# A change to a kernel

A Trainium2 kernel in raw Bass. Each change is traced through the code before it is run; then its result is given, and at the end why.

## The inputs

The reference program's inputs, by name, type and shape:

~~~text
x: float32 [64, 64, 128]
ctx_512: float32 [64, 64, 64]
itok_BxS2xS_0_7: int32 [64, 64, 64]
L0_attn_Wq: float32 [128, 128]
L0_attn_bq: float32 [128]
L0_attn_Wk: float32 [128, 128]
L0_attn_bk: float32 [128]
L0_attn_Wv: float32 [128, 128]
L0_attn_bv: float32 [128]
L0_attn_Wbeta: float32 [16, 128]
L0_attn_bbeta: float32 [16]
L0_attn_Wo: float32 [128, 128]
L0_attn_bo: float32 [128]
L0_attn_wq_conv: float32 [128, 4]
L0_attn_bq_conv: float32 [128]
L0_attn_wk_conv: float32 [128, 4]
L0_attn_bk_conv: float32 [128]
L0_attn_wv_conv: float32 [128, 4]
L0_attn_bv_conv: float32 [128]
L0_attn_norm_w: float32 [8]
L0_xattn_proj_in: float32 [8, 256, 128]
L0_xattn_proj_out: float32 [8, 128, 256]
L0_ffn_ln1_w: float32 [128]
L0_ffn_ln1_b: float32 [128]
L0_ffn_ln2_w: float32 [128]
L0_ffn_ln2_b: float32 [128]
L0_ffn_w_qkv: float32 [128, 384]
L0_ffn_b_qkv: float32 [384]
L0_ffn_w_o: float32 [128, 128]
L0_ffn_b_o: float32 [128]
L0_ffn_w_gate: float32 [128, 8]
L0_ffn_w1: float32 [8, 128, 512]
L0_ffn_b1: float32 [8, 512]
L0_ffn_w2: float32 [8, 512, 128]
L0_ffn_b2: float32 [8, 128]
~~~

## The kernel

This version passes the check below. Parts that the changes do not touch are left out, as marked.

~~~python
from contextlib import ExitStack
import concourse.bass as bass
from concourse import mybir
F32 = mybir.dt.float32
F32R = mybir.dt.float32r
I32 = mybir.dt.int32
ALU = mybir.AluOpType
ACT = mybir.ActivationFunctionType
AX = mybir.AxisListType
P = 128
B, S, D = 64, 64, 128
NTOK = B * S
H, HD = 16, 8
TAPS = 4
GT = 512
G = NTOK // GT
GB = GT // S
TILES = GT // P
# ... lines 19 to 25 left out
NE, FH = 8, 512
FC = FH // P
# ... lines 28 to 37 left out
def done(g):
    return g + (1 + CREDIT)
def free2(g):
    return g + 1
# ... lines 42 to 44 left out
    return bass.AP(tensor=t.tensor, offset=offset, ap=[list(d) for d in dims])
# ... lines 46 to 49 left out
        def sem(name):
            return whole.enter_context(nc.semaphore(name))
# ... lines 52 to 79 left out
            w["stored"] = [sem(f"kq_stored{c}") for c in range(NCH)]
# ... lines 81 to 90 left out
            return dump_tok(nc, w["x1"], out, sem)
# ... lines 92 to 95 left out
            return dump_tok(nc, w["x2"], out, sem)
# ... lines 97 to 103 left out
            return dump_tok(nc, w["x1"], out, sem)
# ... lines 105 to 120 left out
def weights_stage(nc, a, w, sem):
    raw_in, col_in, made, set_up, turned, moved_even, moved_odd, folded = (
        sem(n) for n in ("raw_in", "col_in", "made", "set_up", "turned", "moved_even", "moved_odd", "folded"))
    with ExitStack() as ctx:
# ... lines 125 to 128 left out
        NT = 4 + XE * XC * 2
# ... lines 130 to 164 left out
        def _(pool):
            ident, headsel = w["ident"], w["headsel"]
# ... lines 167 to 178 left out
        def _(pe):
            pe.wait_ge(set_up, 3)
            pe.wait_ge(raw_in, 7 * 16)
            for b in range(NT // 4):
                if b >= 2:
                    pe.wait_ge(moved_odd if b % 2 else moved_even, b // 2)
                for i in range(4):
                    t = 4 * b + i - 4
                    if b == 0:
                        src = raw[:, i, :]
                    elif t < XE * XC:
                        src = raw_pin[:, t, :]
                    else:
                        t -= XE * XC
                        src = raw_pout[:, t // XC, (t % XC) * P:(t % XC + 1) * P]
                    last = nc.tensor.transpose(bank[b % 2][:, i, :], src, w["ident"][:])
                last.then_inc(turned, 1)
            nc.tensor.transpose(bank_b[:], raw_b[:], w["ident"][0:H, 0:H]).then_inc(turned, 1)
# ... lines 197 to 213 left out
def all_groups(eng, group):
    group(0, 0)
    with eng.Fori(0, (G - 2) // 2) as it:
        group(it * 2 + 1, 1)
        group(it * 2 + 2, 0)
    group(G - 1, 1)
def first(g):
    return isinstance(g, int) and g == 0
def final(g):
    return isinstance(g, int) and g == G - 1
def last_two(g):
    return isinstance(g, int) and g >= G - 2
def project_stage(nc, a, w, sem):
# ... lines 227 to 233 left out
    with ExitStack() as ctx:
        def mem(name, shape):
            return [ctx.enter_context(nc.sbuf_tensor(f"{name}{i}", shape, F32)) for i in range(2)]
# ... lines 237 to 265 left out
                    last = nc.tensor.transpose(ps_t[j][:, i * P:(i + 1) * P], xs[j][:, i, :], w["ident"][:])
                last.then_inc(x_turned, 1)
            def group(g, j):
                pe.wait_ge(xT_ready, g + 1)
                for i in range(4):
                    if i < 3:
                        pe.wait_ge(first_tap, g * 3 + (i + 1))
                    elif not first(g):
                        pe.wait_ge(beta_ready, g)
                    lhsT = w["wT"][:, i, :] if i < 3 else w["wbT"][:].rearrange("p h d -> p (h d)")
                    nc.tensor.matmul(ps_p[i][:].rearrange("p b s -> p (b s)"), lhsT, xT[j][:],
                                     start=True, stop=True).then_inc(proj_done, 1)
                if not final(g):
                    turn(g + 1, 1 - j)
# ... lines 280 to 282 left out
        def _(act):
# ... lines 284 to 289 left out
            def group(g, j):
                for i in range(3):
# ... lines 292 to 294 left out
                    nc.scalar.activation(pad[j][:, i, :, TAPS - 1:PAD], ps_p[i][:], ACT.Identity,
                                         bias=cols[:, i:i + 1]).then_inc(padded, 1)
                    nc.scalar.activation(conv[j][:, i, :, :], ps_p[i][:], ACT.Identity,
                                         bias=cols[:, C_FOLD + i:C_FOLD + i + 1],
# ... lines 299 to 302 left out
                nc.scalar.activation(cols_of(w["bT"], g), ps_p[3][:], ACT.Sigmoid,
                                     bias=cols[:, C_BETA:C_BETA + 1]).then_inc(beta_ready, 1)
# ... lines 305 to 338 left out
def scale_stage(nc, a, w, scr, sem):
# ... lines 340 to 345 left out
    with ExitStack() as ctx:
        def mem(name, shape):
            return [ctx.enter_context(nc.sbuf_tensor(f"sc_{name}{i}", shape, F32)) for i in range(2)]
# ... lines 349 to 369 left out
        def _(act):
            for t, name in ((w["pick_w"], "ctx_512"), (w["pick_e"], "itok_BxS2xS_0_7")):
                for b2 in range(2):
                    src = dram_ap(a[name], b2 * XK * S, [[S, XK], [2 * XK * S, B // 2], [1, S]])
# ... lines 374 to 380 left out
            def group(c, j):
                act.wait_ge(summed, c + 1)
                nc.scalar.activation(norm[j][:], ps_n[j][:, 0:NN], ACT.Sqrt).then_inc(rooted, 1)
                if not final(c):
                    squares(c + 1, 1 - j)
                act.wait_ge(inverted, c + 1)
                if not isinstance(c, int) or c >= 2:
                    act.wait_ge(turned, c - 1)
                nc.scalar.activation(rexp[j][:], norm[j][:].unsqueeze(2).to_broadcast([P, NN, HD]), ACT.Identity
                                     ).then_inc(spread, 1)
# ... lines 391 to 404 left out
            def group(c, j):
                if not final(c):
                    add_squares(c + 1, 1 - j)
                pe.wait_ge(spread, c + 1)
                if not isinstance(c, int) or c >= 2:
                    pe.wait_ge(rb_ready, c - 1)
                    pe.wait_ge(q_scaled, c - 1)
                for i in range(2):
                    for n in range(TILES):
                        o = (i * TILES + n) * H
                        last = nc.tensor.transpose(ps_r[j][:, i, n * P:(n + 1) * P],
                                                   rexp[j][:, o:o + H, :].rearrange("p h d -> p (h d)"), w["ident"][:])
                last.then_inc(turned, 1)
# ... lines 418 to 421 left out
            def group(c, j):
                pool.wait_ge(rb_ready, c + 1)
                if not isinstance(c, int):
                    carry_pool(nc, w, j)
                nc.gpsimd.tensor_tensor(chunk(vT, c), chunk(vT, c), rb[j][:], ALU.mult).then_inc(v_scaled, 1)
# ... lines 427 to 443 left out
            def group(c, j):
                invert(c, j)
                if not first(c):
                    scale(c - 1, 1 - j)
            all_groups(dve, group)
            scale(NCH - 1, 1)
def load_replicated(sp, w, scr, column, cb):
    for t, name in ((w["krep"], "k_scr"), (w["qrep"], "q_scr")):
        for i in range(HD):
            src = dram_ap(scr[name], column + i * NTOK, [[HD * NTOK, H], [0, HD], [1, CH * B]])
            sp.dma_start(t[cb][:, i, :, :].rearrange("p t b -> p (t b)"), src).then_inc(w["kq_in"][cb], 16)
def delta_stage(nc, a, w, scr, sem):
# ... lines 456 to 467 left out
    with ExitStack() as ctx:
        def mem(name, shape, n=2, dt=F32):
            return [ctx.enter_context(nc.sbuf_tensor(f"{name}{i}", shape, dt)) for i in range(n)]
# ... lines 471 to 495 left out
        def _(act):
# ... lines 497 to 513 left out
            for n in range(NIT * XE):
                turn, e = n // XE, n % XE
                part = pick_e[:, turn * PT:(turn + 1) * PT, :].rearrange("p n s -> p (n s)")
# ... lines 517 to 528 left out
        def _(pool):
# ... lines 530 to 538 left out
            for t in range(S):
# ... lines 540 to 547 left out
                if t % 2:
                    e, turn = t // 2 % XE, t // TURN
                    part = pick_w[:, turn * PT:(turn + 1) * PT, :].rearrange("p n s -> p (n s)")
# ... lines 551 to 596 left out
                        last = nc.tensor.matmul(ps_o[hc % 2][:, 0:HC * B], w["ident"][:],
                                                qs[hc % 2][:, i, :, :].rearrange("p t b -> p (t b)"),
                                                start=(i == 0), stop=(i == HD - 1))
# ... lines 600 to 608 left out
def carry_pool(nc, w, place=0):
    nc.gpsimd.tensor_tensor(w["idle_pool"][:, place:place + 1], w["halfpow"][:, 0:1], w["halfpow"][:, 0:1], ALU.mult)
class LayerNorm:
    def __init__(self, nc, ctx, sem, w, name):
        self.nc, self.w = nc, w
        self.stats, self.mean, self.var, self.rstd = (
            [ctx.enter_context(nc.sbuf_tensor(f"{name}_{what}{i}", [P, TILES, n], F32)) for i in range(2)]
            for what, n in (("stats", 6), ("mean", 2), ("var", 1), ("rstd", 1)))
        self.stats_done, self.mean_done, self.var_done, self.rstd_done = w["ln_sems"]
        self.before = G * w["ln_stages"]
        w["ln_stages"] += 1
    def moments(self, dve, y, j, g):
        for n in range(TILES):
            last = self.nc.vector.bn_stats(self.stats[j][:, n, :], y[:, n, :])
        last.then_inc(self.stats_done, 1)
        dve.wait_ge(self.stats_done, g + (1 + self.before))
        carry_dve(self.nc, self.w)
        for n in range(TILES):
            last = self.nc.vector.bn_aggr(self.mean[j][:, n, :], self.stats[j][:, n, :])
        last.then_inc(self.mean_done, 1)
        dve.wait_ge(self.mean_done, g + (1 + self.before))
        self.nc.vector.tensor_scalar(self.var[j][:], self.mean[j][:, :, 1:2], LN_EPS, None, ALU.add
                                     ).then_inc(self.var_done, 1)
    def root(self, pool, halfpow, j, g):
        pool.wait_ge(self.var_done, g + (1 + self.before))
        self.nc.gpsimd.tensor_tensor(self.rstd[j][:].rearrange("p n o -> p (n o)"),
                                     self.var[j][:].rearrange("p n o -> p (n o)"), halfpow[:, 0:TILES],
                                     ALU.pow).then_inc(self.rstd_done, 1)
    def normalise(self, dve, y, dst, j, g):
        dve.wait_ge(self.rstd_done, g + (1 + self.before))
        for n in range(TILES):
            last = self.nc.vector.tensor_scalar(dst[:, n, :], y[:, n, :], self.mean[j][:, n, 0:1],
                                                self.rstd[j][:, n, :], ALU.subtract, ALU.mult)
        return last
def group_tiles(t, g):
    return t[:, bass.ds(g * TILES, TILES), :]
def group_cols(t, g):
    return t[:, bass.ds(g * GT, GT)]
def mix_in_stage(nc, a, w, sem):
    x_in = [sem("mi_x_in0"), sem("mi_x_in1")]
    (squared, summed, rooted, inverted, spread, turned, normed, projected, biased, added, x1_ready, x1_turned, x1T_ready, x1_kept) = (
        sem("mi_" + n) for n in (
            "squared", "summed", "rooted", "inverted", "spread", "turned", "normed", "projected", "biased", "added", "x1_ready",
            "x1_turned", "x1T_ready", "x1_kept"))
    x = a["x"].rearrange("b s d -> (b s) d")
    cols = w["cols"]
    with ExitStack() as ctx:
        def mem(name, shape):
            return [ctx.enter_context(nc.sbuf_tensor(f"mi_{name}{i}", shape, F32)) for i in range(2)]
        def bank(name, shape):
            return [ctx.enter_context(nc.psum_tensor(f"mi_{name}{i}", shape, F32)) for i in range(2)]
# ... lines 660 to 665 left out
        x1 = mem("x1", [P, TILES, D])
        ps_s = bank("ps_s", [P, 512])
        ps_r, = [ctx.enter_context(nc.psum_tensor("mi_ps_r", [P, GB, S], F32))]
        ps_y = bank("ps_y", [P, TILES, D])
        ps_t, = [ctx.enter_context(nc.psum_tensor("mi_ps_t", [P, TILES, P], F32))]
        ln = LayerNorm(nc, ctx, sem, w, "mi_ln")
# ... lines 672 to 687 left out
        def _(act):
# ... lines 689 to 692 left out
            def root(x, j):
                act.wait_ge(summed, x + 1)
                nc.scalar.activation(rms[j][:], ps_s[j][:, 0:TILES * H], ACT.Sqrt, bias=cols[:, C_EPS:C_EPS + 1],
                                     scale=1.0 / HD).then_inc(rooted, 1)
# ... lines 697 to 700 left out
            def group(g, j):
                if not final(g):
                    repeat(g + 1, 1 - j)
                if not last_two(g):
                    squares(g + 2, j)
                    root(g + 2, j)
                act.wait_ge(x1_turned, done(g))
                nc.scalar.activation(group_cols(w["x1T"], g), ps_t[:].rearrange("p n d -> p (n d)"), ACT.Identity
                                     ).then_inc(x1T_ready, 1)
# ... lines 710 to 748 left out
            def group(g, j):
                if not final(g):
                    turn_norms(g + 1, 1 - j)
                if not last_two(g):
                    add_squares(g + 2, j)
                if not final(g):
                    project(g + 1, 1 - j)
                pe.wait_ge(x1_ready, g + 1)
                pe.wait_ge(x1T_ready, g + 1)
                for n in range(TILES):
                    last = nc.tensor.transpose(ps_t[:, n, :], x1[j][:, n, :], w["ident"][:])
                last.then_inc(x1_turned, 1)
# ... lines 761 to 807 left out
            def group(g, j):
                if not final(g):
                    add_bias(g + 1, 1 - j)
                ln.root(pool, w["halfpow"], j, g)
                pool.wait_ge(x1_ready, g + 1)
                if not isinstance(g, int):
                    carry_pool(nc, w)
                nc.gpsimd.tensor_copy(group_tiles(w["x1"], g), x1[j][:]).then_inc(x1_kept, 1)
# ... lines 816 to 818 left out
def xattn_stage(nc, w, scr, sem):
    gates_in = [sem("xa_gates_in0"), sem("xa_gates_in1")]
    NJ = XE * XC
    NB = 4
    NS = 8
    LAG = 4
    COPY_AT, TURN_AT, ADD_AT, NORM_AT = 5, 7, 9, 13
# ... lines 826 to 831 left out
    with ExitStack() as ctx:
        def mem(name, shape, n=2, dt=F32):
            return [ctx.enter_context(nc.sbuf_tensor(f"xa_{name}{i}", shape, dt)) for i in range(n)]
        def bank(name, shape, n):
            return [ctx.enter_context(nc.psum_tensor(f"xa_{name}{i}", shape, F32)) for i in range(n)]
# ... lines 837 to 843 left out
        ps_h = bank("ps_h", [P, GT], NB)
        ps_o = bank("ps_o", [P, GT], 2)
        ps_t, = bank("ps_t", [P, TILES, D], 1)
        ln = LayerNorm(nc, ctx, sem, w, "xa_ln")
# ... lines 848 to 857 left out
        def _(sp):
            sp.wait_ge(w["gates_stored"], w["all_gates"])
            def load(g, j):
                src = dram_ap(scr["gate_scr"], g * GT, [[0, P], [NTOK, XE], [1, GT]])
# ... lines 862 to 880 left out
                    last = nc.tensor.transpose(ps_t[:, n, :], oT[j][:, n * P:(n + 1) * P], w["ident"][:])
# ... lines 882 to 919 left out
            def group(g, j):
                for m in range(NJ):
                    act.wait_ge(relued, g * NJ + (m + 1))
                    wait(act, used, g * NJ + (m + 1 - NS))
                    nc.scalar.activation(hid_hi[m % NS][:], hid[m % NB][:], ACT.Identity).then_inc(high, 1)
                    if m == COPY_AT and not first(g):
                        copy_sum(g - 1, 1 - j)
                    if m == NEXT_AT and not final(g):
                        split_x(g + 1, 1 - j)
# ... lines 929 to 936 left out
        def _(dve):
            def add(x, j):
                dve.wait_ge(turned, done(x))
                nc.vector.tensor_tensor(y[j][:], group_tiles(w["x1"], x), ps_t[:], ALU.add).then_inc(added, 1)
                dve.wait_ge(added, x + 1)
                ln.moments(dve, y[j], j, x)
            def normalise(x, j):
                ln.normalise(dve, y[j], group_tiles(w["x2"], x), j, x).then_inc(x2_ready, 1)
                dve.wait_ge(x2_ready, x + 1)
                if not isinstance(x, int):
                    carry_dve(nc, w)
                for n in range(TILES):
                    t = bass.ds(x * TILES + n, 1)
                    last = nc.vector.bn_stats(w["stats"][:, t, :].rearrange("p n s -> p (n s)"),
                                              w["x2"][:, t, :].rearrange("p n d -> p (n d)"))
                last.then_inc(stats_done, 1)
# ... lines 953 to 968 left out
            for b in range(NJ // 4):
                part = slice(4 * b, 4 * b + 4)
# ... lines 971 to 977 left out
        def _(pool):
# ... lines 979 to 984 left out
            def group(g, j):
                for m in range(NJ):
                    if m % NB != BY_DVE:
                        pool.wait_ge(high, g * NJ + (m + 1))
                        nc.gpsimd.tensor_tensor(hid_lo[m % NS][:], hid[m % NB][:], hid_hi[m % NS][:].bitcast(F32),
                                                ALU.subtract).then_inc(low_pool, 1)
                    if m == ADD_AT + 1 and not first(g):
                        ln.root(pool, w["halfpow"], 1 - j, g - 1)
                    if m == NEXT_AT + 1 and not final(g):
                        split_x(g + 1, 1 - j)
            split_x(0, 0)
            for b in range(NJ // 4):
                part = slice(4 * b, 4 * b + 4)
                pool.wait_ge(w_high, 2 * b + 2)
                nc.gpsimd.tensor_tensor(pout_lo[:, part, :], w["poutT"][:, part, :], pout_hi[:, part, :].bitcast(F32),
                                        ALU.subtract).then_inc(pout_split, 1)
            all_groups(pool, group)
            ln.root(pool, w["halfpow"], 1, G - 1)
def attend_stage(nc, a, w, sem):
# ... lines 1004 to 1006 left out
    NPR = GB // 2
    AHEAD = 2
    NW = 11
    NT = NTOK // P
# ... lines 1011 to 1020 left out
    with ExitStack() as ctx:
        def mem(name, shape, n=2):
            return [ctx.enter_context(nc.sbuf_tensor(f"at_{name}{i}", shape, F32)) for i in range(n)]
        def bank(name, shape, n):
            return [ctx.enter_context(nc.psum_tensor(f"at_{name}{i}", shape, F32)) for i in range(n)]
# ... lines 1026 to 1049 left out
        h2T = mem("h2T", [P, GT])
# ... lines 1051 to 1061 left out
        def _(sp):
            sp.dma_start(wqkv[:].rearrange("p a d -> p (a d)"), a["L0_ffn_w_qkv"]).then_inc(weights_in, 16)
            for half in range(2):
                for b2 in range(2):
                    src = dram_ap(a["L0_ffn_w_o"], half * HD * D, [[2 * HD * D, H // 2], [D, HD], [1, D]])
                    sp.dma_start(wo[b2 * 64:(b2 + 1) * 64, half, :], src).then_inc(weights_in, 16)
                    src = dram_ap(a["L0_ffn_b_qkv"], 2 * D + half * HD, [[2 * HD, H // 2], [1, HD], [1, 1]])
                    sp.dma_start(bv[b2 * 64:(b2 + 1) * 64, half:half + 1], src).then_inc(weights_in, 16)
            sp.dma_start(wg[:], a["L0_ffn_w_gate"]).then_inc(weights_in, 16)
            sp.dma_start(bo[:], dram_ap(a["L0_ffn_b_o"], 0, [[0, P], [1, D]])).then_inc(weights_in, 16)
# ... lines 1072 to 1077 left out
            sp.wait_ge(w["experts_in"], NE * 32)
        @block.gpsimd
        def _(pool):
# ... lines 1081 to 1088 left out
            def output(x, j):
                ln2.root(pool, w["halfpow"], j, x)
                pool.wait_ge(h_ready, done(x))
                if not isinstance(x, int):
                    carry_pool(nc, w, 0)
                nc.gpsimd.tensor_tensor(group_tiles(w["x1"], x), h[j][:], group_tiles(w["x2"], x), ALU.add
                                        ).then_inc(summed, 1)
                pool.wait_ge(h2_ready, done(x))
                if not isinstance(x, int):
                    carry_pool(nc, w, 1)
                nc.gpsimd.tensor_copy(group_cols(w["h2T"], x), h2T[j][:]).then_inc(h2_kept, 1)
# ... lines 1100 to 1104 left out
            def group(g, j):
                if not final(g):
                    twin(g + 1)
                if not isinstance(g, int) or g >= 2:
                    pool.wait_ge(h_ready, free2(g))
                    carry_pool(nc, w, 2)
                nc.gpsimd.tensor_tensor(xb[j][:], group_tiles(w["x2"], g),
                                        bo[:].unsqueeze(1).to_broadcast([P, TILES, D]), ALU.add).then_inc(x2_biased, 1)
                if not first(g):
                    output(g - 1, 1 - j)
# ... lines 1115 to 1120 left out
        def _(pe):
# ... lines 1122 to 1130 left out
                    last = nc.tensor.transpose(tiles_m[:, n, :], xh[j][:, n, :], w["ident"][:])
# ... lines 1132 to 1195 left out
                    last = nc.tensor.transpose(tiles_m[:, n, :], hh[j][:, n, :], w["ident"][:])
                last.then_inc(hh_turned, 1)
            def route(x, j):
                pe.wait_ge(h2_ready, done(x))
# ... lines 1200 to 1253 left out
        def _(act):
            act.sem_inc(p_copied, CREDIT)
            act.sem_inc(logits_ready, CREDIT)
            act.wait_ge(moments, 2)
# ... lines 1258 to 1265 left out
            def read_k(x, j):
                act.wait_ge(k_proj, x + 1)
                for r in range(RG):
                    rows = slice(32 * r, 32 * r + 32)
                    last = nc.scalar.activation(kx[j][rows, :, r, :], batches_m[rows], ACT.Identity,
                                                bias=cols[rows, C_QKV + 1:C_QKV + 2])
                last.then_inc(k_read, 1)
            def read_v(x, j, half):
                act.wait_ge(v_proj, x * 2 + (half + 1))
                for r2 in range(2):
                    rows = slice(r2 * S, (r2 + 1) * S)
                    src = ps_m[rows, :].rearrange("p (n x y d) -> p n x y d", x=2, y=4, d=HD)[:, :, r2, :, :]
# ... lines 1278 to 1280 left out
            def copy_turned(n, b):
                act.wait_ge(p_turned, n * UB + (b + 1))
                nc.scalar.activation(pT[b][:], ps_p[b][:], ACT.Identity).then_inc(p_copied, 1)
# ... lines 1284 to 1287 left out
            def read_mix(x):
                act.wait_ge(c_turned, x + 1)
                src = ps_m[:].rearrange("p (n h s) -> p n h s", n=NPR, h=2)
                for b2 in range(2):
                    rows = slice(b2 * 64, (b2 + 1) * 64)
                    for half in range(2):
                        last = nc.scalar.activation(cT[rows, :, half, b2, :], src[rows, :, half, :], ACT.Identity,
                                                    bias=bv[rows, half:half + 1])
                last.then_inc(c_copied, 1)
            def read_h2(x, j):
                act.wait_ge(hh_turned, x + 1)
                act.wait_ge(h2_kept, free2(x))
                nc.scalar.activation(h2T[j][:], ps_m[:], ACT.Identity, bias=cols[:, C_LN2B:C_LN2B + 1],
                                     scale=cols[:, C_LN2W:C_LN2W + 1]).then_inc(h2_ready, 1)
            def read_logits(x):
                act.wait_ge(routed, x + 1)
                nc.scalar.activation(group_tiles(w["logits"], x),
                                     ps_m[:, 0:TILES * NE].rearrange("p (n e) -> p n e", e=NE), ACT.Identity
                                     ).then_inc(logits_ready, 1)
            def group(g, j):
                ahead, behind = not final(g), not first(g)
# ... lines 1309 to 1334 left out
            all_groups(act, group)
# ... lines 1336 to 1339 left out
        def _(dve):
            for h4 in range(RG):
                nc.vector.tensor_reduce(qmask[:, h4:h4 + 1], w["headsel"][:, h4:H:RG], AX.X, ALU.add).then_inc(mask_made, 1)
            for t in range(NT):
                last = nc.vector.bn_aggr(mean[:, t, :], w["stats"][:, t, :])
            last.then_inc(moments, 1)
            dve.wait_ge(moments, 1)
            nc.vector.tensor_scalar(var[:], mean[:, :, 1], LN_EPS, None, ALU.add).then_inc(moments, 1)
            dve.wait_ge(mask_made, 4)
            nc.vector.tensor_scalar(qmask[:], qmask[:], float(HD) ** -0.5, None, ALU.mult).then_inc(mask_made, 1)
# ... lines 1350 to 1354 left out
            nc.vector.reciprocal(r, dev[:]).then_inc(moments, 1)
            dve.wait_ge(moments, 3)
            nc.vector.tensor_tensor(dev[:], r, r, ALU.mult).then_inc(moments, 1)
            dve.wait_ge(moments, 4)
            nc.vector.tensor_tensor(dev[:], dev[:], var[:], ALU.mult).then_inc(moments, 1)
            dve.wait_ge(moments, 5)
            nc.vector.tensor_scalar(dev[:], dev[:], -0.5, 1.5, ALU.mult, ALU.add).then_inc(moments, 1)
            dve.wait_ge(moments, 6)
            nc.vector.tensor_tensor(r, r, dev[:], ALU.mult).then_inc(moments, 1)
            dve.wait_ge(moments, 7)
            def normalise_x(x, j):
                if not isinstance(x, int) or x >= 2:
                    dve.wait_ge(xh_turned, x - 1)
                for n in range(TILES):
                    t = bass.ds(x * TILES + n, 1)
                    last = nc.vector.tensor_scalar(xh[j][:, n, :], w["x2"][:, t, :].rearrange("p n d -> p (n d)"),
                                                   mean[:, t, 0:1].rearrange("p n o -> p (n o)"),
                                                   rstd[:, t, :].rearrange("p n o -> p (n o)"), ALU.subtract, ALU.mult)
                last.then_inc(xh_ready, 1)
            def read_q(x, j):
                dve.wait_ge(q_proj, x + 1)
                for h4 in range(RG):
                    last = nc.vector.tensor_scalar(qx[j][:, :, h4, :], batches_m, cols[:, C_QKV:C_QKV + 1],
                                                   qmask[:, h4:h4 + 1], ALU.add, ALU.mult)
                last.then_inc(q_read, 1)
            def shift(n, u):
# ... lines 1381 to 1384 left out
                nc.vector.tensor_tensor(prob[u][:].rearrange("p x r s -> p (x r) s"), sc,
                                        top[u % 2][:].unsqueeze(2).to_broadcast([P, 2 * UB * RG, S]),
                                        ALU.subtract).then_inc(shifted, 1)
            def divide(n, j, u):
# ... lines 1389 to 1394 left out
                for half in range(2):
                    rows = slice(half * S, (half + 1) * S)
                    last = nc.vector.tensor_tensor(cx[j][rows, u * 16:u * 16 + 16, :], mix_slots[rows, :, half, 0:HD],
                                                   rden[u % 2][rows, :].unsqueeze(2).to_broadcast([S, UB * 8, HD]),
                                                   ALU.mult)
                last.then_inc(c_ready, 1)
            def residual(x, j):
                dve.wait_ge(x2_biased, x + 1)
                dve.wait_ge(summed, free2(x))
                dve.wait_ge(o_proj, x + 1)
                nc.vector.tensor_tensor(h[j][:], xb[j][:], tiles_m, ALU.add).then_inc(h_ready, 1)
                dve.wait_ge(h_ready, done(x))
                ln2.moments(dve, h[j], j, x)
            def normalise_h(x, j):
                ln2.normalise(dve, h[j], hh[j], j, x).then_inc(hh_ready, 1)
            def group(g, j):
                ahead, behind = not final(g), not first(g)
# ... lines 1412 to 1417 left out
                    elif behind:
                        divide(n - 1, 1 - j, NU - 1)
                    if u == 3 and behind:
                        normalise_h(g - 1, 1 - j)
                    if u < AHEAD or ahead:
                        shift(n + AHEAD, (u + AHEAD) % NU)
                    if u == 0 and ahead:
                        read_q(g + 1, 1 - j)
                    if u == 2 and behind:
                        residual(g - 1, 1 - j)
            normalise_x(0, 0)
            read_q(0, 0)
            for u in range(AHEAD):
                shift(u, u)
            all_groups(dve, group)
            divide(G * NU - 1, 1, NU - 1)
            residual(G - 1, 1)
            normalise_h(G - 1, 1)
# ... lines 1436 to 1444 stand in the diff
     combined, o_ready) = (sem("mo_" + n) for n in (
         "exped", "route", "ranked", "share_ready", "we_copied", "we_turned", "weT_ready", "biased",
         "hidden", "gelued", "used", "combined", "o_ready"))
    with ExitStack() as ctx:
        def mem(name, shape, n=2):
            return [ctx.enter_context(nc.sbuf_tensor(f"mo_{name}{i}", shape, F32)) for i in range(n)]
        def bank(name, shape, n):
            return [ctx.enter_context(nc.psum_tensor(f"mo_{name}{i}", shape, F32)) for i in range(n)]
        b1_rows, = mem("b1_rows", [NJ, P], 1)
        b1, = mem("b1", [P, NE, FC], 1)
        b2, = mem("b2", [NE, D], 1)
# ... lines 1456 to 1471 stand in the diff
        ps_w = ps_w_all[0:NE, :]
        ps_b, = bank("ps_b", [P, TILES, D], 1)
        ln = LayerNorm(nc, ctx, sem, w, "mo_ln")
        block = ctx.enter_context(nc.Block())
        outv = out.rearrange("b s d -> (b s) d")
        @block.sync
        def _(sp):
            sp.dma_start(b1_rows[:], a["L0_ffn_b1"].rearrange("e (c p) -> (e c) p", p=P)).then_inc(b_in, 16)
            sp.dma_start(b2[:], a["L0_ffn_b2"]).then_inc(b_in, 16)
            with sp.Fori(0, G // 2) as it:
# ... lines 1482 to 1488 stand in the diff
        @block.gpsimd
        def _(pool):
            for e in range(NE):
# ... lines 1492 to 1524 stand in the diff
            pe.sem_inc(we_turned, CREDIT)
# ... lines 1526 to 1572 stand in the diff
            act.wait_ge(b1_turned, 1)
# ... lines 1574 to 1594 stand in the diff
            def link(ins):
# ... lines 1596 to 1601 stand in the diff
            link(nc.vector.tensor_tensor(ps[:], lg[:], m1[:].unsqueeze(2).to_broadcast(wide), ALU.subtract))
            dve.wait_ge(exped, 1)
            dve.wait_ge(ranked, NE)
            def pick(src, m, r, onehot):
                link(nc.vector.tensor_reduce(m[:], src[:], AX.X, ALU.max))
                link(nc.vector.tensor_tensor(cand[:], src[:], m[:].unsqueeze(2).to_broadcast(wide), ALU.is_equal))
# ... lines 1608 to 1645 stand in the diff
    import numpy as _np
    import concourse.bacc as _bacc
    from concourse import mybir as _mybir
    from concourse.bass_utils import run_bass_kernel_spmd as _run
    nc = _bacc.Bacc("TRN2", target_bir_lowering=False, num_devices=1)
    arrays, args = {}, {}
    for name in inputs:
        v = _np.ascontiguousarray(inputs[name])
        arrays[f"in_{name}_dram"] = v
        args[name] = nc.dram_tensor(f"in_{name}_dram", v.shape, _mybir.dt.from_np(v.dtype), kind="ExternalInput").ap()
    out = nc.dram_tensor("out_0_dram", _OUT_SHAPE, F32, kind="ExternalOutput").ap()
    decoder_layer(nc, args, out, DEBUG)
    r = _run(nc, [arrays], core_ids=[0])
    return r.results[0]["out_0_dram"]
DEBUG = None
~~~

## The check

Each version is built for the chip and then run in the instruction-level simulator with its race detector on. The run must end, and the outputs must be finite and agree with the reference within bounds. A version can fail by a data race, a semaphore race, a deadlock, NaN or inf, wrong values, a read of memory that it has not written, or a refusal by the build. The simulator fills memory that was never written with NaN and refuses most reads of bytes that still belong to an earlier tile.

## Change 1, to the kernel above

~~~diff
--- before.py
+++ after.py
@@ -1436,9 +1436,12 @@
 def moe_stage(nc, a, w, out, sem):
     NJ = NE * FC
     HB = 4
+    ROOT_AT, NORM_AT = 7, 1
     GB_ = 2 * FC
     NT = NTOK // P
-    w1_split, h2_high, h2_split = sem("mo_w1_split"), sem("mo_h2_high"), sem("mo_h2_split")
+    w_high, w1_split_dve, w1_split, w2_split, h2_high, h2_split, gel_high, gel_split = (sem("mo_" + n) for n in (
+        "w_high", "w1_split_dve", "w1_split", "w2_split", "h2_high", "h2_split", "gel_high", "gel_split"))
+    DVE_W1 = 2
     b_in, b1_turned, b1_ready = sem("mo_b_in"), sem("mo_b1_turned"), sem("mo_b1_ready")
     stored = [sem("mo_stored0"), sem("mo_stored1")]
     (exped, route, ranked, share_ready, we_copied, we_turned, weT_ready, biased, hidden, gelued, used,
@@ -1456,16 +1459,22 @@
         def part(name, shape):
             return ctx.enter_context(nc.sbuf_tensor(f"mo_{name}", shape, F32R))
         w1_hi, w1_lo = part("w1_hi", [P, NE * FC, P]), part("w1_lo", [P, NE * FC, P])
+        w2_hi, w2_lo = part("w2_hi", [P, NE * FC, D]), part("w2_lo", [P, NE * FC, D])
         h2_hi, h2_lo = ([part(f"{n}{i}", [P, GT]) for i in range(2)] for n in ("h2_hi", "h2_lo"))
+        gel_hi, gel_lo = ([part(f"{n}{i}", [P, GT]) for i in range(GB_)] for n in ("gel_hi", "gel_lo"))
+        w1_parts = [(w["w1"][e // 4][:, e % 4 * FC:(e % 4 + 1) * FC, :], w1_hi[:, e * FC:(e + 1) * FC, :],
+                     w1_lo[:, e * FC:(e + 1) * FC, :]) for e in range(NE)]
+        w2_parts = [(w["w2"][:, e * FC * D:(e + 1) * FC * D].rearrange("p (c d) -> p c d", d=D),
+                     w2_hi[:, e * FC:(e + 1) * FC, :], w2_lo[:, e * FC:(e + 1) * FC, :]) for e in range(NE)]
         share, = mem("share", [P, NT, NE], 1)
-        first, second, cand, ps = mem("rt", [P, NT, NE], 4)
+        top1, top2, cand, ps = mem("rt", [P, NT, NE], 4)
         m1, m2, r1, r2 = mem("rs", [P, NT], 4)
         rank, = mem("rank", [P, NE], 1)
         we = mem("we", [P, TILES, NE])
         weT = mem("weT", [NE, GT])
-        gel = mem("gel", [P, GT], GB_)
-        acc = mem("acc", [P, TILES, D])
-        fin = mem("fin", [P, TILES, D])
+        free = w["x2"][:].rearrange("p (k n) d -> p k n d", n=TILES)
+        gel = [free[:, k, :, :].rearrange("p n d -> p (n d)") for k in range(HB)]
+        acc, fin = ([free[:, k + i, :, :] for i in range(2)] for k in (HB, HB + 2))
         ps_h = bank("ps_h", [P, GT], HB)
         ps_y = bank("ps_y", [P, TILES, D], 2)
         ps_w_all, = bank("ps_w", [P, GT], 1)
@@ -1482,7 +1491,7 @@
                 for j in range(2):
                     g = it * 2 + j
                     sp.wait_ge(o_ready, g + 1)
-                    sp.dma_start(outv[bass.ds(g * GT, GT), :].rearrange("(n p) d -> p n d", p=P), fin[j][:]
+                    sp.dma_start(outv[bass.ds(g * GT, GT), :].rearrange("(n p) d -> p n d", p=P), fin[j]
                                  ).then_inc(stored[j], 16)
             for j in range(2):
                 sp.wait_ge(stored[j], 16 * (1 + G // 2))
@@ -1492,33 +1501,18 @@
                 nc.gpsimd.memset(rank[:, e:e + 1], float(NE - e)).then_inc(ranked, 1)
             for j in range(2):
                 pool.sem_inc(stored[j], 16)
-            def split_h2(x, j):
-                if not isinstance(x, int) or x >= 2:
-                    pool.wait_ge(hidden, (x - 1) * NJ)
-                if not isinstance(x, int):
-                    carry_pool(nc, w, j)
-                nc.gpsimd.tensor_copy(h2_hi[j][:], group_cols(w["h2T"], x)).then_inc(h2_high, 1)
-                pool.wait_ge(h2_high, x + 1)
-                if not isinstance(x, int):
-                    carry_pool(nc, w, 2 + j)
-                nc.gpsimd.tensor_tensor(h2_lo[j][:], group_cols(w["h2T"], x), h2_hi[j][:].bitcast(F32), ALU.subtract
-                                        ).then_inc(h2_split, 1)
-            def split_w1(e):
-                src = w["w1"][e // 4][:, e % 4 * FC:(e % 4 + 1) * FC, :]
-                hi, lo = (t[:, e * FC:(e + 1) * FC, :] for t in (w1_hi, w1_lo))
-                nc.gpsimd.tensor_copy(hi, src).then_inc(w1_split, 1)
-                pool.wait_ge(w1_split, 2 * e + 1)
+            for e in range(DVE_W1, NE):
+                src, hi, lo = w1_parts[e]
+                pool.wait_ge(w_high, 2 * e + 1)
                 nc.gpsimd.tensor_tensor(lo, src, hi.bitcast(F32), ALU.subtract).then_inc(w1_split, 1)
-            split_h2(0, 0)
-            for e in range(NE):
-                split_w1(e)
-            split_h2(1, 1)
-            with pool.Fori(0, G // 2 - 1) as it:
-                for j in range(2):
-                    g = it * 2 + j
-                    ln.root(pool, w["halfpow"], j, g)
-                    split_h2(g + 2, j)
-            ln.root(pool, w["halfpow"], 0, G - 2)
+            def group(g, j):
+                for m in range(NJ):
+                    pool.wait_ge(gel_high, g * NJ + (m + 1))
+                    nc.gpsimd.tensor_tensor(gel_lo[m % GB_][:], gel[m % HB], gel_hi[m % GB_][:].bitcast(F32),
+                                            ALU.subtract).then_inc(gel_split, 1)
+                    if m == ROOT_AT and not first(g):
+                        ln.root(pool, w["halfpow"], 1 - j, g - 1)
+            all_groups(pool, group)
             ln.root(pool, w["halfpow"], 1, G - 1)
         @block.tensor
         def _(pe):
@@ -1526,47 +1520,51 @@
             pe.sem_inc(used, 2)
             pe.wait_ge(b_in, 32)
             nc.tensor.transpose(ps_w_all[:, 0:NJ], b1_rows[:], w["ident"][0:NJ, 0:NJ]).then_inc(b1_turned, 1)
-            with pe.Fori(0, G // 2) as it:
-                for j in range(2):
-                    g = it * 2 + j
-                    pe.wait_ge(h2_split, g + 1)
-                    def up(e):
-                        pe.wait_ge(w1_split, 2 * e + 2)
+            def group(g, j):
+                pe.wait_ge(h2_split, g + 1)
+                def up(e):
+                    if first(g):
+                        pe.wait_ge(w1_split_dve if e < DVE_W1 else w1_split, e + 1 if e < DVE_W1 else e + 1 - DVE_W1)
+                    for c in range(FC):
+                        m = e * FC + c
+                        pe.wait_ge(gelued, g * NJ + (m + 1))
+                        for n, (wt, x) in enumerate(((w1_hi, h2_hi), (w1_hi, h2_lo), (w1_lo, h2_hi))):
+                            last = nc.tensor.matmul(ps_h[m % HB][:], wt[:, e * FC + c, :], x[j][:],
+                                                    start=(n == 0), stop=(n == 2))
+                        last.then_inc(hidden, 1)
+                def down(e):
+                    if first(g):
+                        pe.wait_ge(w2_split, e + 1)
+                    pe.wait_ge(gel_split, g * NJ + (e * FC + FC))
+                    pe.wait_ge(combined, g * NE + (e + 1))
+                    for n in range(TILES):
                         for c in range(FC):
                             m = e * FC + c
-                            pe.wait_ge(gelued, g * NJ + (m + 1))
-                            for n, (wt, x) in enumerate(((w1_hi, h2_hi), (w1_hi, h2_lo), (w1_lo, h2_hi))):
-                                last = nc.tensor.matmul(ps_h[m % HB][:], wt[:, e * FC + c, :], x[j][:],
-                                                        start=(n == 0), stop=(n == 2))
-                            last.then_inc(hidden, 1)
-                    def down(e):
-                        pe.wait_ge(gelued, g * NJ + (e * FC + FC + HB))
-                        pe.wait_ge(combined, g * NE + (e + 1))
-                        for n in range(TILES):
-                            for c in range(FC):
-                                last = nc.tensor.matmul(ps_y[e % 2][:, n, :],
-                                                        gel[(e * FC + c) % GB_][:, n * P:(n + 1) * P],
-                                                        w["w2"][:, (e * FC + c) * D:(e * FC + c + 1) * D], start=(c == 0), stop=(c == FC - 1))
-                        last.then_inc(used, 1)
-                    up(0)
-                    up(1)
-                    pe.wait_ge(we_copied, g + 1)
-                    pe.wait_ge(weT_ready, g + 1)
-                    for n in range(TILES):
-                        last = nc.tensor.transpose(ps_w[:, n * P:(n + 1) * P], we[j][:, n, :], w["ident"][:])
-                    last.then_inc(we_turned, 1)
-                    down(0)
-                    up(2)
-                    pe.wait_ge(weT_ready, g + 2)
-                    pe.wait_ge(combined, g * NE + 2)
-                    for n in range(TILES):
-                        last = nc.tensor.matmul(ps_b[:, n, :], weT[j][:, n * P:(n + 1) * P], b2[:], start=True, stop=True)
-                    last.then_inc(biased, 1)
-                    for e in range(3, NE):
-                        down(e - 2)
-                        up(e)
-                    down(NE - 2)
-                    down(NE - 1)
+                            for k, (x, wt) in enumerate(((gel_hi, w2_hi), (gel_hi, w2_lo), (gel_lo, w2_hi))):
+                                last = nc.tensor.matmul(ps_y[e % 2][:, n, :], x[m % GB_][:, n * P:(n + 1) * P],
+                                                        wt[:, m, :], start=(c == 0 and k == 0),
+                                                        stop=(c == FC - 1 and k == 2))
+                    last.then_inc(used, 1)
+                up(0)
+                up(1)
+                pe.wait_ge(we_copied, g + 1)
+                pe.wait_ge(weT_ready, g + 1)
+                for n in range(TILES):
+                    last = nc.tensor.transpose(ps_w[:, n * P:(n + 1) * P], we[j][:, n, :], w["ident"][:])
+                last.then_inc(we_turned, 1)
+                down(0)
+                up(2)
+                pe.wait_ge(weT_ready, g + 2)
+                pe.wait_ge(combined, g * NE + 2)
+                for n in range(TILES):
+                    last = nc.tensor.matmul(ps_b[:, n, :], weT[j][:, n * P:(n + 1) * P], b2[:], start=True, stop=True)
+                last.then_inc(biased, 1)
+                for e in range(3, NE):
+                    down(e - 2)
+                    up(e)
+                down(NE - 2)
+                down(NE - 1)
+            all_groups(pe, group)
         @block.scalar
         def _(act):
             act.sem_inc(gelued, HB)
@@ -1574,21 +1572,30 @@
             nc.scalar.copy(b1[:].rearrange("p e c -> p (e c)"), ps_w_all[:, 0:NJ]).then_inc(b1_ready, 1)
             act.wait_ge(b1_ready, 1)
             act.sem_inc(weT_ready, 1)
+            def high_parts(start, end):
+                for e in range(start, end):
+                    for src, hi, lo in (w1_parts[e], w2_parts[e]):
+                        nc.scalar.activation(hi, src, ACT.Identity).then_inc(w_high, 1)
+            high_parts(0, DVE_W1)
             act.wait_ge(route, 2)
             nc.scalar.activation(ps[:], ps[:], ACT.Exp).then_inc(exped, 1)
-            with act.Fori(0, G // 2) as it:
-                for j in range(2):
-                    g = it * 2 + j
-                    for e in range(NE):
-                        act.wait_ge(used, g * NE + (e + 1))
-                        for c in range(FC):
-                            m = e * FC + c
-                            act.wait_ge(hidden, g * NJ + (m + 1))
-                            nc.scalar.activation(gel[m % GB_][:], ps_h[m % HB][:], ACT.Gelu_apprx_tanh,
-                                                 bias=b1[:, e, c:c + 1]).then_inc(gelued, 1)
-                        if e == 1:
-                            act.wait_ge(we_turned, done(g))
-                            nc.scalar.copy(weT[j][:], ps_w).then_inc(weT_ready, 1)
+            high_parts(DVE_W1, NE)
+            def group(g, j):
+                for e in range(NE):
+                    act.wait_ge(used, g * NE + (e + 1))
+                    for c in range(FC):
+                        m = e * FC + c
+                        act.wait_ge(hidden, g * NJ + (m + 1))
+                        if not first(g) or m >= HB:
+                            act.wait_ge(gel_split, g * NJ + (m + 1 - HB))
+                        nc.scalar.activation(gel[m % HB], ps_h[m % HB][:], ACT.Gelu_apprx_tanh,
+                                             bias=b1[:, e, c:c + 1]).then_inc(gelued, 1)
+                        act.wait_ge(gelued, g * NJ + (m + 1 + HB))
+                        nc.scalar.activation(gel_hi[m % GB_][:], gel[m % HB], ACT.Identity).then_inc(gel_high, 1)
+                    if e == 1:
+                        act.wait_ge(we_turned, done(g))
+                        nc.scalar.activation(weT[j][:], ps_w, ACT.Identity).then_inc(weT_ready, 1)
+            all_groups(act, group)
         @block.vector
         def _(dve):
             count = [0]
@@ -1596,6 +1603,18 @@
                 count[0] += 1
                 ins.then_inc(route, 1)
                 dve.wait_ge(route, count[0])
+            for e in range(DVE_W1):
+                src, hi, lo = w1_parts[e]
+                dve.wait_ge(w_high, 2 * e + 1)
+                nc.vector.tensor_tensor(lo, src, hi.bitcast(F32), ALU.subtract).then_inc(w1_split_dve, 1)
+            def split_h2(x, j):
+                if not isinstance(x, int) or x >= 2:
+                    dve.wait_ge(hidden, (x - 1) * NJ)
+                nc.vector.tensor_copy(h2_hi[j][:], group_cols(w["h2T"], x)).then_inc(h2_high, 1)
+                dve.wait_ge(h2_high, x + 1)
+                nc.vector.tensor_tensor(h2_lo[j][:], group_cols(w["h2T"], x), h2_hi[j][:].bitcast(F32), ALU.subtract
+                                        ).then_inc(h2_split, 1)
+            split_h2(0, 0)
             lg = w["logits"]
             wide = [P, NT, NE]
             link(nc.vector.tensor_reduce(m1[:], lg[:], AX.X, ALU.max))
@@ -1608,38 +1627,47 @@
                 link(nc.vector.tensor_tensor(cand[:], cand[:], rank[:].unsqueeze(1).to_broadcast(wide), ALU.mult))
                 link(nc.vector.tensor_reduce(r[:], cand[:], AX.X, ALU.max))
                 link(nc.vector.tensor_tensor(onehot[:], cand[:], r[:].unsqueeze(2).to_broadcast(wide), ALU.is_equal))
-            pick(ps, m1, r1, first)
-            link(nc.vector.scalar_tensor_tensor(out=share[:], in0=first[:], scalar=-4.0, in1=ps[:], op0=ALU.mult, op1=ALU.add))
-            pick(share, m2, r2, second)
+            pick(ps, m1, r1, top1)
+            link(nc.vector.scalar_tensor_tensor(out=share[:], in0=top1[:], scalar=-4.0, in1=ps[:], op0=ALU.mult, op1=ALU.add))
+            pick(share, m2, r2, top2)
             link(nc.vector.tensor_tensor(m1[:], m1[:], m2[:], ALU.add))
             link(nc.vector.reciprocal(m1[:], m1[:]))
-            link(nc.vector.tensor_tensor(first[:], first[:], second[:], ALU.add))
-            link(nc.vector.tensor_tensor(first[:], first[:], ps[:], ALU.mult))
-            link(nc.vector.tensor_tensor(share[:], first[:], m1[:].unsqueeze(2).to_broadcast(wide), ALU.mult))
+            link(nc.vector.tensor_tensor(top1[:], top1[:], top2[:], ALU.add))
+            link(nc.vector.tensor_tensor(top1[:], top1[:], ps[:], ALU.mult))
+            link(nc.vector.tensor_tensor(share[:], top1[:], m1[:].unsqueeze(2).to_broadcast(wide), ALU.mult))
             dve.sem_inc(combined, 2)
-            with dve.Fori(0, G // 2) as it:
-                for j in range(2):
-                    g = it * 2 + j
-                    dve.wait_ge(we_turned, free2(g))
-                    nc.vector.tensor_copy(we[j][:], group_tiles(share, g)).then_inc(we_copied, 1)
-                    dve.wait_ge(we_copied, g + 1)
-                    dve.wait_ge(biased, g + 1)
-                    nc.vector.tensor_tensor(acc[j][:], group_tiles(w["x1"], g), ps_b[:], ALU.add).then_inc(share_ready, 1)
-                    for e in range(NE):
-                        dve.wait_ge(used, g * NE + (e + 3))
-                        if e == 0:
-                            dve.wait_ge(share_ready, g + 1)
-                        else:
-                            dve.wait_ge(combined, g * NE + (e + 2))
-                        for n in range(TILES):
-                            last = nc.vector.scalar_tensor_tensor(out=acc[j][:, n, :], in0=ps_y[e % 2][:, n, :],
-                                                                  scalar=we[j][:, n, e:e + 1], in1=acc[j][:, n, :],
-                                                                  op0=ALU.mult, op1=ALU.add)
-                        last.then_inc(combined, 1)
-                    dve.wait_ge(combined, g * NE + (NE + 2))
-                    ln.moments(dve, acc[j], j, g)
-                    dve.wait_ge(stored[j], it * 16 + 16)
-                    ln.normalise(dve, acc[j], fin[j], j, g).then_inc(o_ready, 1)
+            for e in range(NE):
+                src, hi, lo = w2_parts[e]
+                dve.wait_ge(w_high, 2 * e + 2)
+                nc.vector.tensor_tensor(lo, src, hi.bitcast(F32), ALU.subtract).then_inc(w2_split, 1)
+            def result(x, j):
+                dve.wait_ge(stored[j], (x - j) * 8 + 16)
+                ln.normalise(dve, acc[j], fin[j], j, x).then_inc(o_ready, 1)
+            def group(g, j):
+                dve.wait_ge(we_turned, free2(g))
+                nc.vector.tensor_copy(we[j][:], group_tiles(share, g)).then_inc(we_copied, 1)
+                if not final(g):
+                    split_h2(g + 1, 1 - j)
+                dve.wait_ge(we_copied, g + 1)
+                dve.wait_ge(biased, g + 1)
+                nc.vector.tensor_tensor(acc[j], group_tiles(w["x1"], g), ps_b[:], ALU.add).then_inc(share_ready, 1)
+                for e in range(NE):
+                    dve.wait_ge(used, g * NE + (e + 3))
+                    if e == 0:
+                        dve.wait_ge(share_ready, g + 1)
+                    else:
+                        dve.wait_ge(combined, g * NE + (e + 2))
+                    for n in range(TILES):
+                        last = nc.vector.scalar_tensor_tensor(out=acc[j][:, n, :], in0=ps_y[e % 2][:, n, :],
+                                                              scalar=we[j][:, n, e:e + 1], in1=acc[j][:, n, :],
+                                                              op0=ALU.mult, op1=ALU.add)
+                    last.then_inc(combined, 1)
+                    if e == NORM_AT and not first(g):
+                        result(g - 1, 1 - j)
+                dve.wait_ge(combined, g * NE + (NE + 2))
+                ln.moments(dve, acc[j], j, g)
+            all_groups(dve, group)
+            result(G - 1, 1)
 _OUT_SHAPE = (64, 64, 128)
 def kernel(**inputs):
     import os
~~~

### Trace

1. Hunks in order.
 - Head of `moe_stage`: adds `ROOT_AT, NORM_AT = 7, 1`, `DVE_W1 = 2` and semaphores `w_high`, `w1_split_dve`, `w2_split`, `gel_high`, `gel_split`.
 - Buffers: adds `w2_hi/lo` [P,32,128] and eight each of `gel_hi/gel_lo` [P,512]; renames `first, second` to `top1, top2`; `gel` (4), `acc` (2) and `fin` (2) become views of `w["x2"]`.
 - SP: `fin[j]` is an AP.
 - Pool: w1 low parts for e=2..7, gel low parts, `ln.root` one group late.
 - PE: `down` uses three F32R products; loop becomes `all_groups`.
 - ACT: high parts of w1, w2 and gel.
 - DVE: w1 low parts e=0,1, `split_h2`, w2 low parts, `result` one group late.

2. Names. `first(g)` is now called inside `moe_stage`; a local `first` would have hidden the module function. All printed uses became `top1`, so `first` resolves to the function. `final` and `all_groups` are module functions, with G=8: group 0, looped 1..6, group 7.

3. Views. `free` is [P,8,4,128]. `gel` takes k=0..3 flattened to [P,512], `acc` k=4,5, `fin` k=6,7. These are disjoint. Does anything in this stage still need x2? The printed code reads h2T, x1, logits, w1, w2. The last reads of x2 are `output` and `xb` in the attend block, which is a separate block. x2's own allocation scope is in lines left out. `acc[j][:, n, :]` and `y[:, n, :]` both index [P,4,128] views, so shapes agree.

4. Space. New: w2 parts 32 KiB, gel parts 32 KiB; gone: gel 16, acc 4, fin 4 KiB; net +40 KiB per partition. Printed live tensors: x1, x2, h2T, w1, w2 at 16 each = 80; w1 parts 32, w2 parts 32, gel parts 32, h2 parts 8; about 11 for the small ones: roughly 195 KiB. The Trainium skill gives about 208 usable. Whether x1T or other weights still live here is in lines left out, so the total stays open; so does the semaphore total (+5).

5. Weight splitting. ACT increments `w_high` for w1[e] then w2[e]: 2e+1 and 2e+2. DVE waits 1 and 3 for e=0,1; Pool waits 5..15 for e=2..7; DVE waits 2e+2 for w2. All match.
PE `up(e)` waits `w1_split_dve` 1, 2, then `w1_split` e-1: e=2 needs 1, e=7 needs 6; Pool makes six. `down(e)` waits `w2_split` e+1. Each low part follows its high part, so one wait covers both. Later groups have no weight wait, but PE passed every one in group 0.

6. Start-up cycle? ACT does `high_parts(0, 2)`, then waits `route` 2. DVE needs only `w_high` 3 and its own `h2_high` 1 before the first links, so `route` reaches 2. DVE then waits `exped`, which ACT gives, and `ranked` 8, from Pool memsets issued before Pool's first wait. ACT goes on to `high_parts(2, 8)`, freeing Pool and DVE. No cycle.

7. gel slots. At m, ACT waits `gel_split` m-3 before rewriting `gel[m % 4]`: m=4 needs 1, meaning Pool finished m=0, which itself followed ACT's read through `gel_high`. In group 1, m=0 needs 29, which is m=28 of group 0: same slot. ACT then waits `gelued` m+1+4; the credit is 4, so its own GELU has landed before the high copy reads it.
`gel_hi[m % 8]`: ACT passed `used` g*8+e+1 with credit 2, meaning e-1 real downs in group 0, so `down(e-2)`, the reader of m-8, is done. Pool's `gel_lo` write comes after `gel_high`, so it inherits that order. PE's `down(e)` waits `gel_split` for all four tiles of e. ps_h slot m%4 is reused after `gelued` m+1 with credit 4: the tile m-4 was read.

8. Does PE wedge on `gel_split`? `down(0)` comes after `up(1)`, and needs 4. Pool reaches that after w1 splits, which need only `w_high` 15. `up(2)` needs ACT through m=7, which needs `used` 2, already credited. ACT then waits `we_turned` `done(0)`; PE turns we after `up(1)` and before `down(0)`, needing `we_copied` 1, which DVE gives after its w2 splits. This closes.

9. h2 buffers. In group g DVE calls `split_h2(g + 1, 1 - j)`; x=2 waits `hidden` 32, all of group 0; x=7 waits 192, groups 0..5. The slot's previous reader was group x-2, covered. PE group g waits `h2_split` g+1, produced during DVE's group g-1 before its combines. The removed Pool carry instructions: DVE's existing copy `we[j] <- group_tiles(share, g)` runs directly after a register wait, so that form has a printed precedent on DVE, though the carry's purpose is not printed.

10. Delayed normalise. Pool at group g, m=7 waits `var_done` for g-1. DVE's moments(g-1) need downs of g-1, all of which precede PE's group g, and Pool's splits for g-1 are complete. DVE calls `result(g-1)` after e=1, waiting `rstd_done`; Pool gets there from m=7, which needs only `up(0)`, `up(1)`. No loop.
Slots: mean/rstd[1-j] belong to g-1, while moments(g) writes j. acc[j] for g overwrites g-2, whose normalise ran in DVE's group g-1 at e=1; later `combined` completions on that strict FIFO engine have been waited.
`stored[j]` threshold `(x - j) * 8 + 16`: x=0,1 give 16 (Pool's credit), x=2 gives 32, x=6,7 give 64 = credit plus three stores. SP's closing 80 is met after four stores per slot.

11. PSUM and operands. `down` has n outermost, start at c=0,k=0, stop at c=3,k=2, so only one group is open per ps_y bank. `combined` g*8+e+1 with credit 2 means combine e-2 has read ps_y[e%2]. Banks: 4+2+1+1 = 8, unchanged. Matmul operands are both F32R and written as F32R; Pool touches SBUF only. Three products keep hi*hi, hi*lo and lo*hi, so the omitted lo*lo term is small. `weT` via Identity replaces the copy, with the same waits.

12. Weighing. No printed line gives a fault. Riskiest is the reuse of `gel_hi[m % GB_]` and the x2-backed `gel`; `act.wait_ge(used, g * NE + (e + 1))` and `act.wait_ge(gel_split, ...)` close them. The remaining risk is a build refusal over space or semaphores, whose totals rest on lines left out. The forecast is a pass.

Verdict before the run: it passes the check (chance of passing: 77 in 100).

### Result

The version passed the check.

## Why change 1 passed

A near version deadlocked:

~~~text
DeadlockException: Deadlock detected!
simulate(): machine quiescent with 35 timeline(s) still parked — deadlock:
  core 0 I-10110: parked on SemWait { wait: SyncWait { sync_type: semaphore, id: 244, ant_name: Some("mo_route"), wait_mode: sem_ge_imm, wait_value: Some(2), wait_reg: None }, receive_overhead_ns: 8 }
  core 0 I-11019: parked on SemWait { wait: SyncWait { sync_type: semaphore, id: 230, ant_name: Some("mo_w_high"), wait_mode: sem_ge_imm, wait_value: Some(1), wait_reg: None }, receive_overhead_ns: 7 }
[cut]
~~~

From that version to this one:

~~~diff
--- before.py
+++ after.py
@@ -1573,9 +1573,12 @@
             act.wait_ge(b1_ready, 1)
             act.sem_inc(weT_ready, 1)
+            def high_parts(start, end):
+                for e in range(start, end):
+                    for src, hi, lo in (w1_parts[e], w2_parts[e]):
+                        nc.scalar.activation(hi, src, ACT.Identity).then_inc(w_high, 1)
+            high_parts(0, DVE_W1)
             act.wait_ge(route, 2)
             nc.scalar.activation(ps[:], ps[:], ACT.Exp).then_inc(exped, 1)
-            for e in range(NE):
-                for src, hi, lo in (w1_parts[e], w2_parts[e]):
-                    nc.scalar.activation(hi, src, ACT.Identity).then_inc(w_high, 1)
+            high_parts(DVE_W1, NE)
             def group(g, j):
                 for e in range(NE):
~~~

The start-up order across ACT and DVE is what the near version broke. DVE's first wait in its w1 loop is `dve.wait_ge(w_high, 2 * e + 1)`, so 1 and then 3 for the two parts of `DVE_W1 = 2`, before any `link`. ACT's `act.wait_ge(route, 2)` is met only by DVE's first two links.

In the near version ACT issued every `w_high` increment after that `route` wait. Its message shows both ends: one instruction parked on `mo_route` at 2, another on `mo_w_high` at 1. The message prints no engine. By the code those are ACT's Exp wait and DVE's e=0 wait, the only wait on `w_high` at 1.

Here `high_parts(0, DVE_W1)` stands before `act.wait_ge(route, 2)`. It makes four increments, so DVE's 1 and 3 are met, `split_h2(0, 0)` waits only on DVE's own `h2_high`, and the links raise `route` to 2. `high_parts(DVE_W1, NE)` then brings `w_high` to 16, enough for Pool's 15 and DVE's last w2 wait of 16.

The rule comes from the code: an engine that waits on another's count must first issue whatever that other engine needs from it to reach that count. The message confirms it.

The recycled buffers hold too: `gel_split` guards `gel[m % HB]`, and `used` guards `gel_hi[m % GB_]`.

The trace in hindsight. The forecast was right. Step 6 decided it: it asked about a start-up cycle and closed it with `high_parts(0, 2)` before the `route` wait, the very line the near version lacked. Step 12 ranked the gel buffers as riskiest, though the start-up order is what the near run broke.

Step 4 left the space and semaphore totals open because of left-out lines; the pass shows the build accepted both. Step 3's scope of `w["x2"]` rested on left-out lines, and the pass settles it for the simulator. Step 9 rested the dropped carry instructions on a printed precedent and left their purpose open; the checker accepts the version, and no chip run is shown.

To carry over. When split work is moved so that one engine waits on another's count before its own first increment, list both engines' first waits and increments in program order, and confirm that enough increments precede the wait that would close the loop.
